# Placement of the index and key staging for the gather ring in a two-layer relational GNN kernel with residual and layer norm

A Trainium2 kernel in raw Bass, reviewed for correctness before it was run.

## The reference

~~~python
import numpy as np
import jax
import jax.numpy as jnp
def _softmax(x, axis=-1):
    return jax.nn.softmax(x, axis=axis)
def _gelu(x):
    return jax.nn.gelu(x, approximate=True)
def _silu(x):
    return jax.nn.silu(x)
def _sigmoid(x):
    return jax.nn.sigmoid(x)
def _layernorm(x, axis=-1, eps=1e-05):
    m = jnp.mean(x, axis=axis, keepdims=True)
    v = jnp.var(x, axis=axis, keepdims=True)
    return (x - m) / jnp.sqrt(v + eps)
def _scatter_add(tgt, idx, src, axis=0):
    return tgt.at[idx].add(src)
def _segment_sum(src, seg, n):
    return jax.ops.segment_sum(src, seg, n)
kernel_name = 'mk_gnn_resnorm_d1_gnn_r8_d672a9'
def setup_inputs(seed: int=0):
    np.random.seed(seed)
    _w = jnp.asarray
    def _rec_inputs():
        import jax
        import jax.numpy as jnp
        _gk = jax.random.key(seed)
        x = -8.776e-05 + 1 * jax.random.normal(jax.random.fold_in(_gk, 1), (2500, 256), jnp.float32)
        src = jax.random.randint(jax.random.fold_in(_gk, 2), (80000,), 0, 2500, jnp.int32)
        dst = jnp.minimum((2500 * jax.random.uniform(jax.random.fold_in(_gk, 3), (80000,)) ** 2.0).astype(jnp.int32), 19999)
        _o = jnp.argsort(dst, stable=True)
        src = src[_o]
        dst = dst[_o]
        edge_type_8 = jax.random.randint(jax.random.fold_in(_gk, 12), (80000,), 0, 8, jnp.int32)
        return (x, src, dst, edge_type_8)
    x, src, dst, edge_type_8 = _rec_inputs()
    def _L0_gnn_setup():
        import jax, jax.numpy as jnp
        import numpy as np
        N_NODES = 2500
        N_EDGES = 40000
        D = 256
        R = 8
        def _xavier(key, shape):
            fan_in, fan_out = (shape[-2], shape[-1])
            bound = float(np.sqrt(6.0 / (fan_in + fan_out)))
            return jax.random.uniform(key, shape, jnp.float32, -bound, bound)
        def _rgcn_layer(x, W, self_w, b, src, dst, edge_type, num_nodes):
            xW = jnp.einsum('ni,rio->rno', x, W)
            msg = xW[edge_type, src]
            agg = jax.ops.segment_sum(msg, dst, num_segments=num_nodes)
            return agg + x @ self_w + b
        key = jax.random.key(seed)
        ks = jax.random.split(key, 10)
        x = jax.random.normal(ks[0], (N_NODES, D), jnp.float32)
        edge_index = jax.random.randint(ks[1], (2, N_EDGES), 0, N_NODES)
        edge_type = jax.random.randint(ks[2], (N_EDGES,), 0, R)
        W1 = _xavier(ks[3], (R, D, D))
        self_w1 = _xavier(ks[4], (D, D))
        b1 = jnp.zeros((D,), jnp.float32)
        W2 = _xavier(ks[5], (R, D, D))
        self_w2 = _xavier(ks[6], (D, D))
        b2 = jnp.zeros((D,), jnp.float32)
        return {'x': x, 'W1': W1, 'self_w1': self_w1, 'b1': b1, 'W2': W2, 'self_w2': self_w2, 'b2': b2, 'edge_index': edge_index, 'edge_type': edge_type}
    _L0_gnn_all = _L0_gnn_setup()
    _L0_gnn_in = {k: v for k, v in _L0_gnn_all.items() if k in ('W1', 'self_w1', 'b1', 'W2', 'self_w2', 'b2')}
    del _L0_gnn_all
    return {'x': x, 'src': src, 'dst': dst, 'edge_type_8': edge_type_8, 'L0_gnn_W1': _L0_gnn_in['W1'], 'L0_gnn_self_w1': _L0_gnn_in['self_w1'], 'L0_gnn_b1': _L0_gnn_in['b1'], 'L0_gnn_W2': _L0_gnn_in['W2'], 'L0_gnn_self_w2': _L0_gnn_in['self_w2'], 'L0_gnn_b2': _L0_gnn_in['b2']}
def reference(x, src, dst, edge_type_8, L0_gnn_W1, L0_gnn_self_w1, L0_gnn_b1, L0_gnn_W2, L0_gnn_self_w2, L0_gnn_b2):
    import jax
    import jax.numpy as jnp
    def _L0_gnn_ref(x, W1, self_w1, b1, W2, self_w2, b2, edge_index, edge_type):
        import jax, jax.numpy as jnp
        import numpy as np
        N_NODES = 2500
        N_EDGES = 40000
        D = 256
        R = 8
        def _xavier(key, shape):
            fan_in, fan_out = (shape[-2], shape[-1])
            bound = float(np.sqrt(6.0 / (fan_in + fan_out)))
            return jax.random.uniform(key, shape, jnp.float32, -bound, bound)
        def _rgcn_layer(x, W, self_w, b, src, dst, edge_type, num_nodes):
            xW = jnp.einsum('ni,rio->rno', x, W)
            msg = xW[edge_type, src]
            agg = jax.ops.segment_sum(msg, dst, num_segments=num_nodes)
            return agg + x @ self_w + b
        src, dst = (edge_index[0], edge_index[1])
        h = _rgcn_layer(x, W1, self_w1, b1, src, dst, edge_type, N_NODES)
        h = jax.nn.relu(h)
        out = _rgcn_layer(h, W2, self_w2, b2, src, dst, edge_type, N_NODES)
        return out
    edge_index = jnp.stack([src, dst])
    x = _layernorm(x + _L0_gnn_ref(x, L0_gnn_W1, L0_gnn_self_w1, L0_gnn_b1, L0_gnn_W2, L0_gnn_self_w2, L0_gnn_b2, edge_index, edge_type_8), axis=-1)
    return x
_drawn_inputs = setup_inputs
def setup_inputs(seed=0):
    import zlib
    import numpy as np
    out = dict(_drawn_inputs(seed))
    spreads = {'L0_gnn_b1': (0.0, 0.37), 'L0_gnn_b2': (0.0, 0.8)}
    factors = {}
    for name, (base, spread) in spreads.items():
        noise = np.random.default_rng([zlib.crc32(name.encode()), seed]).standard_normal(out[name].shape)
        drawn = base * np.exp(spread * noise) if base else spread * noise
        out[name] = jnp.asarray(drawn.astype(out[name].dtype))
    for name, factor in factors.items():
        out[name] = (out[name] * factor).astype(out[name].dtype)
    return out
~~~

## The kernel before

This version failed with a data race:

~~~text
RaceCondition: Single-core race (core 0)
WRITE(src_now) without proper synchronization with prior op READ(src_now) that updates landed10 to 16, but this WRITE only waited on landed10 >= 0.
Prior Instruction I-267 :  PL DMACopy out=[dt.float32@rows_set+2560:[[3072, 128], [1, 256]]] in=[dt.float32@in_x_dram_set:[[256, 2500], [1, 256]], dt.uint32@src_now_set+10:[[24, 128], [1, 1]], R[Pool_last_index_265]] queue=qPoolDynamic mode=Copy oob_is_err=True cce_op=AluOpType.bypass single_packet=False ant_dge_precooked=False  update:S[landed10]+=16
Current Instruction I-2063 : DVE TensorCopy out=[dt.uint32@src_now_set:[[24, 128], [1, 12]]] in=[dt.uint16@src_col_set:R[DVE_tmp_2068][[636, 128], [1, 12]]]  update:S[staged]++1
~~~

~~~python
from contextlib import ExitStack
import concourse.bass as bass
from concourse import mybir
F32 = mybir.dt.float32
I32 = mybir.dt.int32
U32 = mybir.dt.uint32
ALU = mybir.AluOpType
ACT = mybir.ActivationFunctionType
AX = mybir.AxisListType
def gnn_resnorm(nc, x, src, dst, edge_type, w1, self_w1, b1, w2, self_w2, b2, out):
    N, D = x.shape
    E = src.shape[0]
    R = w1.shape[0]
    P = 128
    HALVES = D // P
    TILES = E // P
    SPAN = P // R
    COLS = SPAN * R
    NODES = 125
    NT = N // NODES
    NC = NODES * R
    LP = 125
    LT = TILES // LP
    RING = 12
    BODY = 2 * RING
    LOOPS = TILES // BODY
    REST = TILES - LOOPS * BODY
    LISTED = TILES - REST + RING
    OH = 4
    PIECES = 6
    MARGIN = 6
    EPS = 1e-5
    ACC = (N + SPAN) * R
    assert HALVES == 2 and TILES * P == E and NT * NODES == N and LP * LT == TILES
    assert REST == 1 and COLS == P and RING // 2 == PIECES
    with ExitStack() as ctx:
        def sb(name, shape, dt):
            return ctx.enter_context(nc.sbuf_tensor(name, shape, dt))
        def ps(name, shape, dt=F32):
            return ctx.enter_context(nc.psum_tensor(name, shape, dt))
        def sem(name):
            return ctx.enter_context(nc.semaphore(name))
        sums = sb("sums", [P, HALVES, ACC], F32)
        weights = sb("weights", [P, R + 1, HALVES, D], F32)
        rows = sb("rows", [P, RING, D], F32)
        onehot = sb("onehot", [P, OH, COLS], F32)
        packed = sb("packed", [P, HALVES, R, NODES], F32)
        own = sb("own", [NODES, D], F32)
        own_t = sb("own_t", [P, HALVES, NODES], F32)
        result = sb("result", [NODES, D], F32)
        src_col = sb("src_col", [P, LISTED], mybir.dt.uint16)
        key_col = sb("key_col", [P, LISTED], mybir.dt.uint16)
        src_now = sb("src_now", [P, 2, RING], U32)
        key_now = sb("key_now", [P, 2, RING], F32)
        ident = sb("ident", [P, P], F32)
        offset_row = sb("offset_row", [1, TILES + 7], I32)
        bias = sb("bias", [1, D], F32)
        ones = sb("ones", [1, P], F32)
        zero = sb("zero", [P, 1], F32)
        scalars_row = sb("scalars_row", [1, 32], I32)
        shift = sb("shift", [P, 1], F32)
        row_sum = sb("row_sum", [NODES, NT], F32)
        neg_mean = sb("neg_mean", [NODES, NT], F32)
        square_sum = sb("square_sum", [NODES, NT], F32)
        spread = sb("spread", [NODES, NT], F32)
        src_list = rows[0:LP, 0:5, :].rearrange("p a b -> p (a b)")[:, 0:LT * P].bitcast(I32)
        dst_list = rows[0:LP, 3:6, :].rearrange("p a b -> p (a b)")[:, 0:LT * P].bitcast(I32)
        typ_list = rows[0:LP, 6:9, :].rearrange("p a b -> p (a b)")[:, 0:LT * P].bitcast(I32)
        src_f = rows[0:LP, 9:12, :].rearrange("p a b -> p (a b)")[:, 0:LT * P]
        scratch = packed.rearrange("p a b c -> p (a b c)")
        key_f = scratch[0:LP, 0:LT * P]
        least = scratch[0:LP, 640:645]
        most = scratch[0:LP, 648:653]
        offset_f = scratch[0:LP, 656:661].bitcast(I32)
        width = scratch[0:LP, 664:669]
        widest = scratch[0:LP, 672:673]
        limit = scratch[0:NT, 680:681]
        last_f = scratch[0:NT, 681:682]
        offsets_nt = own.rearrange("p a -> p a")
        tile_no = scratch[0:NT, 704:704 + TILES]
        offsets_nt = scratch[0:NT, 1332:1332 + TILES].bitcast(I32)
        reach = rows[0:NT, 0:3, :].rearrange("p a b -> p (a b)")[:, 0:TILES]
        iota_sb = result[0:1, 0:1]
        banks = [ps(f"bank{i}", [P, 512]) for i in range(OH + 4)]
        product = [banks[i][:, 0:D].rearrange("p (h c) -> p h c", h=HALVES) for i in range(OH)]
        ps_out = banks[OH][0:NODES, 0:D]
        ps_own = banks[OH + 1][:, 0:HALVES * NODES].rearrange("p (h c) -> p h c", h=HALVES)
        ps_iota = banks[OH + 2][:, 0:COLS]
        ps_widest = banks[OH + 3][0:1, 0:LP]
        ps_last = banks[OH][0:1, 0:NT]
        hidden = nc.dram_tensor("hidden", (N, D), F32).ap()
        offset_dram = nc.dram_tensor("offset_dram", (1, TILES), I32).ap()
        s_lists = sem("s_lists")
        s_small = sem("s_small")
        s_const = sem("s_const")
        s_prep = sem("s_prep")
        s_prep_mm = sem("s_prep_mm")
        s_prep_out = sem("s_prep_out")
        s_off_st = sem("s_off_st")
        s_off_ld = sem("s_off_ld")
        s_last = sem("s_last")
        s_tables = sem("s_tables")
        s_tables_end = sem("s_tables_end")
        s_scalars = sem("s_scalars")
        s_iota = sem("s_iota")
        s_iota_ps = sem("s_iota_ps")
        s_zero = sem("s_zero")
        s_reach = sem("s_reach")
        cleared_here = sem("cleared_here")
        staged = sem("staged")
        keyed = sem("keyed")
        landed = [sem(f"landed{j}") for j in range(RING)]
        hot = sem("hot")
        multiplied = sem("multiplied")
        added = sem("added")
        weights_in = sem("weights_in")
        own_in = sem("own_in")
        own_turned = sem("own_turned")
        own_t_ready = sem("own_t_ready")
        packed_ready = sem("packed_ready")
        cleared = sem("cleared")
        transformed = sem("transformed")
        result_ready = sem("result_ready")
        hidden_out = sem("hidden_out")
        stat = sem("stat")
        x_staged = sem("x_staged")
        x_landed = sem("x_landed")
        x_hot = sem("x_hot")
        x_multiplied = sem("x_multiplied")
        x_dve = sem("x_dve")
        s_var = sem("s_var")
        s_sd = sem("s_sd")
        s_rstd = sem("s_rstd")
        s_norm_a = sem("s_norm_a")
        s_norm_v = sem("s_norm_v")
        s_out = sem("s_out")
        block = ctx.enter_context(nc.Block())
        LAST, PASSES = 0, NT
        M0, A0 = RING, OH
        def rows_before(layer, j):
            return layer * (LOOPS * 2 + (1 if j < REST else 0)) * 16
        @block.sync
        def _(sp):
            sp.dma_start(dst_list, dst.rearrange("(p e) -> p e", p=LP)).then_inc(s_lists, 16)
            sp.dma_start(src_list, src.rearrange("(p e) -> p e", p=LP)).then_inc(s_lists, 16)
            sp.dma_start(typ_list, edge_type.rearrange("(p e) -> p e", p=LP)).then_inc(s_lists, 16)
            sp.wait_ge(s_prep, 2)
            sp.dma_start(offset_dram.rearrange("a (p t) -> (a p) t", p=LP), offset_f).then_inc(s_off_st, 16)
            sp.wait_ge(s_off_st, 16)
            sp.dma_start(offset_row[:, 0:TILES], offset_dram).then_inc(s_off_ld, 16)
            sp.dma_start(offsets_nt, offset_dram.broadcast_to((NT, TILES))).then_inc(s_off_ld, 16)
            for layer, (w, sw, b, table) in enumerate(((w1, self_w1, b1, x), (w2, self_w2, b2, hidden))):
                if layer:
                    sp.wait_ge(transformed, layer * NT)
                for r in range(R):
                    sp.dma_start(weights[:, r, :, :], w[r].rearrange("(h p) o -> p h o", p=P)).then_inc(weights_in, 16)
                sp.dma_start(weights[:, R, :, :], sw.rearrange("(h p) o -> p h o", p=P)).then_inc(weights_in, 16)
                sp.dma_start(bias[:, :], b.rearrange("(a o) -> a o", a=1)).then_inc(weights_in, 16)
                if layer:
                    sp.wait_ge(hidden_out, 16 * NT)
                with sp.Fori(0, NT) as n:
                    sp.wait_ge(transformed, n + layer * NT)
                    sp.dma_start(own[:, :], table[bass.ds(n * NODES, NODES), :]).then_inc(own_in, 16)
                    if layer == 0:
                        sp.wait_ge(result_ready, n + 1)
                        sp.dma_start(hidden[bass.ds(n * NODES, NODES), :], result[:, :]).then_inc(hidden_out, 16)
            normal = sums[:, 0, 0:N * R].rearrange("p (n c) -> p n c", n=NT)[:, :, 0:D]
            out_v = out.rearrange("(n p) d -> p n d", p=NODES)
            cut = NODES // 16 * 16
            for half, done in ((0, s_norm_v), (1, s_norm_a)):
                sp.wait_ge(done, NT // 2)
                a, z = half * NT // 2, (half + 1) * NT // 2
                sp.dma_start(out_v[0:cut, a:z, :], normal[0:cut, a:z, :]).then_inc(s_out, 16)
                sp.dma_start(out_v[cut:NODES, a:z, :], normal[cut:NODES, a:z, :]).then_inc(s_out, 16)
            sp.wait_ge(s_out, 64)
        @block.gpsimd
        def _(pool):
            pool.memset(ident[:, :], 0.0).then_inc(s_const, 1)
            pool.wait_ge(s_const, 1)
            pool.affine_select(out=ident[:, :], in_=ident[:, :], compare_op=ALU.not_equal, fill=1.0,
                               base=0, pattern=[[-1, P]], channel_multiplier=1).then_inc(s_const, 1)
            pool.iota(onehot[:, 0, :], [[1, COLS]], base=0, channel_multiplier=0,
                      allow_small_or_imprecise_dtypes=True).then_inc(s_iota, 1)
            pool.iota(tile_no, [[1, TILES]], base=1, channel_multiplier=0,
                      allow_small_or_imprecise_dtypes=True).then_inc(s_last, 1)
            pool.iota(limit, [[1, 1]], base=NC, channel_multiplier=NC,
                      allow_small_or_imprecise_dtypes=True).then_inc(s_last, 1)
            def gather(table, buf, index):
                return pool.indirect_dma_start(out=rows[:, buf, :], out_offset=None, in_=table,
                                               in_offset=bass.IndirectOffsetOnAxis(ap=index, axis=0))
            pool.wait_ge(s_scalars, 2)
            passes = pool.value_load(scalars_row[0:1, PASSES:PASSES + 1], min_val=0, max_val=N // SPAN + 1)
            need = pool.alloc_register("need")
            for layer, table in enumerate((x, hidden)):
                if layer:
                    pool.wait_ge(hidden_out, 16 * NT)
                with pool.If(passes > 0):
                    with pool.Fori(0, passes):
                        with pool.Fori(0, TILES):
                            pool.wait_ge(x_staged, 1)
                            pool.sem_clear(x_staged)
                            gather(table, 0, src_now[:, 0, 0:1]).then_inc(x_landed, 16)
                with pool.Fori(0, LOOPS) as c:
                    for j in range(BODY):
                        if j % RING == 0:
                            pool.wait_ge(staged, 2 * c + (layer * (2 * LOOPS + 1) + j // RING + 1))
                        pool.reg_mov(need, BODY * c + (M0 + layer * TILES + j - RING + 1))
                        pool.wait_ge(s_scalars, 2)
                        pool.wait_ge(multiplied, need)
                        gather(table, j % RING, src_now[:, j // RING, j % RING:j % RING + 1]).then_inc(landed[j % RING], 16)
                pool.wait_ge(staged, (layer + 1) * (2 * LOOPS + 1))
                pool.wait_ge(multiplied, M0 + layer * TILES + TILES - RING)
                gather(table, 0, src_now[:, 0, 0:1]).then_inc(landed[0], 16)
        @block.tensor
        def _(pe):
            pe.nop().then_inc(multiplied, M0)
            pe.wait_ge(s_const, 2)
            for k, lst in enumerate((key_f, src_f)):
                pe.wait_ge(s_prep, 3 + k)
                for i in range(LT):
                    g = LT * k + i
                    if g >= OH:
                        pe.wait_ge(s_tables, g - OH + 1)
                    pe.transpose(banks[g % OH][:, 0:LP], lst[:, i * P:(i + 1) * P],
                                 ident[0:LP, 0:LP]).then_inc(s_prep_mm, 1)
            pe.wait_ge(s_prep, 5)
            pe.transpose(ps_widest, widest, ident[0:LP, 0:LP]).then_inc(s_prep_mm, 1)
            pe.wait_ge(s_prep, 7)
            pe.transpose(ps_last, last_f, ident[0:NT, 0:NT]).then_inc(s_prep_mm, 1)
            pe.wait_ge(s_scalars, 2)
            passes = pe.value_load(scalars_row[0:1, PASSES:PASSES + 1], min_val=0, max_val=N // SPAN + 1)
            node = pe.alloc_register("node")
            last = pe.alloc_register("last")
            def piece(layer, k):
                n = pe.snap(node, min_val=0, max_val=NT - 1)
                if k == 0:
                    if layer == 0:
                        pe.wait_ge(weights_in, 16 * (R + 2))
                    else:
                        pe.wait_ge(weights_in, 32 * (R + 2))
                    pe.wait_ge(own_in, 16 * n + 16 * (layer * NT + 1))
                    for h in range(HALVES):
                        mm = pe.transpose(ps_own[:, h, :], own[:, h * P:(h + 1) * P], ident[0:NODES, 0:NODES])
                    mm.then_inc(own_turned, 1)
                    pe.wait_ge(result_ready, n + layer * NT)
                    pe.matmul(ps_out[:, :], ones[0:1, 0:NODES], bias[:, :], start=True, stop=False)
                    pe.wait_ge(packed_ready, n + (layer * NT + 1))
                parts = [(h, r) for r in range(R) for h in range(HALVES)]
                cuts = [0, 1, 4, 7, 10, 13, 16]
                for h, r in parts[cuts[k]:cuts[k + 1]]:
                    pe.matmul(ps_out[:, :], packed[:, h, r, :], weights[:, r, h, :], start=False, stop=False)
                if k == PIECES - 1:
                    if layer:
                        pe.matmul(ps_out[:, :], ident[0:NODES, 0:NODES], own[:, :], start=False, stop=False)
                    pe.wait_ge(own_t_ready, n + (layer * NT + 1))
                    for h in range(HALVES):
                        mm = pe.matmul(ps_out[:, :], own_t[:, h, :], weights[:, R, h, :],
                                       start=False, stop=(h == HALVES - 1))
                    mm.then_inc(transformed, 1)
            def multiply(layer, t, buf, oh, hot_need, landed_need, added_need):
                pe.wait_ge(hot, hot_need)
                pe.wait_ge(landed[buf], landed_need)
                pe.wait_ge(added, added_need)
                for h in range(HALVES):
                    mm = pe.matmul(product[oh][:, h, :], rows[:, buf, h * P:(h + 1) * P], onehot[:, oh, :],
                                   start=True, stop=True)
                mm.then_inc(multiplied, 1)
            for layer in range(2):
                with pe.If(passes > 0):
                    with pe.Fori(0, passes):
                        with pe.Fori(0, TILES):
                            pe.wait_ge(x_hot, 1)
                            pe.sem_clear(x_hot)
                            pe.wait_ge(x_landed, 16)
                            pe.sem_clear(x_landed)
                            for h in range(HALVES):
                                mm = pe.matmul(product[0][:, h, :], rows[:, 0, h * P:(h + 1) * P],
                                               onehot[:, 0, :], start=True, stop=True)
                            mm.then_inc(x_multiplied, 1)
                pe.reg_mov(node, 0)
                pe.reg_load(last, scalars_row[0:1, LAST:LAST + 1])
                with pe.Fori(0, LOOPS) as c:
                    for j in range(BODY):
                        t0 = layer * TILES + j
                        multiply(layer, None, j % RING, j % OH,
                                 BODY * c + (t0 + 1),
                                 32 * c + (rows_before(layer, j % RING) + 16 * (j // RING + 1)),
                                 BODY * c + (A0 + t0 + 1 - OH))
                        if j % 2 == 1:
                            q, k = j // RING, (j % RING) // 2
                            done = BODY * c + RING * q
                            with pe.If(pe.snap(last, min_val=0, max_val=TILES) + MARGIN <= done):
                                piece(layer, k)
                                if k == PIECES - 1:
                                    pe.reg_add(node, node, 1)
                                    pe.reg_load(last, scalars_row[0:1, bass.ds(pe.snap(node, min_val=0, max_val=NT - 1), 1)])
                multiply(layer, None, 0, (LOOPS * BODY) % OH, (layer + 1) * TILES,
                         rows_before(layer + 1, 0), A0 + (layer + 1) * TILES - OH)
                with pe.Fori(pe.snap(node, min_val=0, max_val=NT - 1), NT) as m:
                    pe.reg_mov(node, m)
                    for k in range(PIECES):
                        piece(layer, k)
        @block.scalar
        def _(act):
            act.wait_ge(s_zero, 1)
            act.activation(sums[:, 0, :], zero[:, 0:1].broadcast_to((P, ACC)), ACT.Copy).then_inc(cleared, 1)
            act.wait_ge(s_scalars, 2)
            need = act.alloc_register("need")
            for layer in range(2):
                with act.Fori(0, NT) as n:
                    final = act.value_load(scalars_row[0:1, bass.ds(n, 1)], min_val=0, max_val=TILES)
                    act.reg_mov(need, final + (A0 + layer * TILES))
                    act.wait_ge(s_scalars, 2)
                    act.wait_ge(added, need)
                    act.wait_ge(transformed, n + layer * NT)
                    act.activation(packed[:, :, :, :],
                                   sums[:, :, bass.ds(n * NC, NC)].rearrange("p h (m r) -> p h r m", r=R),
                                   ACT.Copy).then_inc(packed_ready, 1)
                    if layer == 0:
                        act.reg_mov(need, n + 1)
                        act.wait_ge(s_scalars, 2)
                        act.wait_ge(packed_ready, need)
                        act.activation(sums[:, :, bass.ds(n * NC, NC)],
                                       zero[:, None, 0:1].broadcast_to((P, HALVES, NC)), ACT.Copy).then_inc(cleared, 1)
                    act.wait_ge(own_turned, n + (layer * NT + 1))
                    act.activation(own_t[:, :, :], ps_own[:, :, :], ACT.Copy).then_inc(own_t_ready, 1)
                    act.reg_mov(need, n + (layer * NT + 1))
                    act.wait_ge(s_scalars, 2)
                    act.wait_ge(transformed, need)
                    if layer == 0:
                        act.wait_ge(hidden_out, 16 * n)
                        act.activation(result[:, :], ps_out[:, :], ACT.Relu).then_inc(result_ready, 1)
                    else:
                        act.activation(sums[0:NODES, 0, bass.ds(n * NC, D)], ps_out[:, :], ACT.Identity,
                                       accum_out=row_sum[:, bass.ds(n, 1)]).then_inc(stat, 1)
                        act.reg_mov(need, 2 * n + 1)
                        act.wait_ge(s_scalars, 2)
                        act.wait_ge(stat, need)
                        act.activation(neg_mean[:, bass.ds(n, 1)], row_sum[:, bass.ds(n, 1)], ACT.Copy,
                                       scale=-1.0 / D).then_inc(stat, 1)
                        act.reg_mov(need, 2 * n + 2)
                        act.wait_ge(s_scalars, 2)
                        act.wait_ge(stat, need)
                        act.activation(result[:, :], ps_out[:, :], ACT.Square, bias=neg_mean[:, bass.ds(n, 1)],
                                       accum_out=square_sum[:, bass.ds(n, 1)]).then_inc(result_ready, 1)
            act.wait_ge(s_var, 1)
            act.activation(spread[:, :], spread[:, :], ACT.Sqrt).then_inc(s_sd, 1)
            act.wait_ge(s_rstd, 2)
            for n in range(NT // 2, NT):
                y = sums[0:NODES, 0, n * NC:n * NC + D]
                act.activation(y, y, ACT.Identity, bias=row_sum[:, n:n + 1],
                               scale=spread[:, n:n + 1]).then_inc(s_norm_a, 1)
        @block.vector
        def _(dve):
            dve.memset(zero[:, :], 0.0).then_inc(s_zero, 1)
            dve.memset(ones[:, :], 1.0).then_inc(added, A0)
            dve.memset(src_col[:, TILES:LISTED], 0).then_inc(s_tables_end, 1)
            dve.memset(key_col[:, TILES:LISTED], 0).then_inc(s_tables_end, 1)
            dve.wait_ge(s_lists, 48)
            lists = dst_list.rearrange("p (t e) -> p t e", t=LT)
            dve.tensor_reduce(least, lists, AX.X, ALU.min).then_inc(s_prep, 1)
            dve.wait_ge(s_prep, 1)
            dve.tensor_scalar(offset_f, least, float(R), None, ALU.mult).then_inc(s_prep, 1)
            for i in range(LT):
                e = slice(i * P, (i + 1) * P)
                op = dve.tensor_scalar(key_f[:, e], dst_list[:, e], least[:, i:i + 1], float(R), ALU.subtract, ALU.mult)
            op.then_inc(s_prep_out, 1)
            dve.wait_ge(s_prep_out, 1)
            dve.tensor_tensor(key_f, key_f, typ_list, ALU.add).then_inc(s_prep, 1)
            dve.tensor_copy(src_f, src_list).then_inc(s_prep, 1)
            dve.tensor_reduce(most, lists, AX.X, ALU.max).then_inc(s_prep_out, 1)
            dve.wait_ge(s_prep_out, 2)
            dve.tensor_tensor(width, most, least, ALU.subtract).then_inc(s_prep_out, 1)
            dve.wait_ge(s_prep_out, 3)
            dve.tensor_reduce(widest, width, AX.X, ALU.max).then_inc(s_prep, 1)
            for k, table in enumerate((key_col, src_col)):
                cols = table[:, 0:TILES].rearrange("p (q i) -> p i q", i=LT)
                for i in range(LT):
                    g = LT * k + i
                    dve.wait_ge(s_prep_mm, g + 1)
                    dve.tensor_copy(cols[:, i, :], banks[g % OH][:, 0:LP]).then_inc(s_tables, 1)
            dve.wait_ge(s_iota, 1)
            dve.tensor_copy(ps_iota[:, :], onehot[:, 0, :]).then_inc(s_iota_ps, 1)
            dve.wait_ge(s_prep_mm, 2 * LT + 1)
            dve.tensor_reduce(scalars_row[0:1, PASSES + 1:PASSES + 2], ps_widest, AX.X,
                              ALU.max).then_inc(s_prep, 1)
            dve.wait_ge(s_prep, 6)
            dve.tensor_scalar(scalars_row[0:1, PASSES:PASSES + 1], scalars_row[0:1, PASSES + 1:PASSES + 2],
                              SPAN.bit_length() - 1, None, ALU.logical_shift_right).then_inc(s_scalars, 1)
            dve.wait_ge(s_off_ld, 32)
            dve.wait_ge(s_last, 2)
            dve.scalar_tensor_tensor(out=reach, in0=offsets_nt, scalar=limit, in1=tile_no,
                                     op0=ALU.is_lt, op1=ALU.mult).then_inc(s_reach, 1)
            dve.wait_ge(s_reach, 1)
            dve.tensor_reduce(last_f, reach, AX.X, ALU.max).then_inc(s_prep, 1)
            dve.wait_ge(s_prep_mm, 2 * LT + 2)
            dve.tensor_copy(scalars_row[0:1, LAST:LAST + NT], ps_last).then_inc(s_scalars, 1)
            dve.memset(sums[:, 1, :], 0.0).then_inc(cleared_here, 1)
            dve.wait_ge(s_tables, 2 * LT)
            dve.wait_ge(s_tables_end, 2)
            dve.wait_ge(s_iota_ps, 1)
            dve.wait_ge(s_scalars, 2)
            passes = dve.value_load(scalars_row[0:1, PASSES:PASSES + 1], min_val=0, max_val=N // SPAN + 1)
            def stage(column, buf):
                dve.tensor_copy(src_now[:, buf, :], src_col[:, bass.ds(column, RING)]).then_inc(staged, 1)
                dve.tensor_copy(key_now[:, buf, :], key_col[:, bass.ds(column, RING)]).then_inc(keyed, 1)
            def make_onehot(oh, key):
                return dve.tensor_scalar(onehot[:, oh, :], ps_iota[:, :], key, None, ALU.is_equal)
            def add(product_buf, offset):
                part = sums[:, :, bass.ds(offset, COLS)]
                return dve.tensor_tensor(part, part, product[product_buf][:, :, :], ALU.add)
            at = dve.alloc_register("at")
            offs = [dve.alloc_register(f"offset{j}") for j in range(BODY)]
            for layer in range(2):
                T0 = layer * TILES
                dve.wait_ge(cleared_here, 1)
                dve.wait_ge(cleared, 1 if layer == 0 else 1 + NT)
                with dve.If(passes > 0):
                    dve.memset(shift[:, :], 0.0).then_inc(x_dve, 1)
                    dve.wait_ge(x_dve, 1)
                    dve.sem_clear(x_dve)
                    with dve.Fori(0, passes) as p:
                        dve.tensor_scalar(shift[:, :], shift[:, :], float(COLS), None, ALU.add).then_inc(x_dve, 1)
                        dve.wait_ge(x_dve, 1)
                        dve.sem_clear(x_dve)
                        with dve.Fori(0, TILES) as t:
                            dve.tensor_copy(src_now[:, 0, 0:1], src_col[:, bass.ds(t, 1)]).then_inc(x_staged, 1)
                            dve.tensor_copy(key_now[:, 0, 0:1], key_col[:, bass.ds(t, 1)]).then_inc(x_dve, 1)
                            dve.wait_ge(x_dve, 1)
                            dve.sem_clear(x_dve)
                            dve.tensor_scalar(onehot[:, 0, :], ps_iota[:, :], shift[:, 0:1], key_now[:, 0, 0:1],
                                              ALU.add, ALU.is_equal).then_inc(x_hot, 1)
                            base = dve.value_load(offset_row[0:1, bass.ds(t, 1)], min_val=0, max_val=N * R)
                            dve.reg_alu(at, dve.to_reg(base + (p + 1) * COLS), N * R, ALU.min)
                            dve.wait_ge(x_multiplied, 1)
                            dve.sem_clear(x_multiplied)
                            add(0, dve.snap(at, min_val=0, max_val=N * R)).then_inc(x_dve, 1)
                            dve.wait_ge(x_dve, 1)
                            dve.sem_clear(x_dve)
                stage(0, 0)
                with dve.Fori(0, LOOPS) as c:
                    dve.reg_load(offs, offset_row[0:1, bass.ds(c * BODY, BODY)])
                    for j in range(BODY + 2):
                        if j < BODY:
                            if j == 0:
                                stage(c * BODY + RING, 1)
                            if j == RING:
                                stage(c * BODY + BODY, 0)
                            if j % RING == 0:
                                dve.wait_ge(keyed, 2 * c + (layer * (2 * LOOPS + 1) + j // RING + 1))
                            dve.wait_ge(multiplied, BODY * c + (M0 + T0 + j - OH + 1))
                            make_onehot(j % OH, key_now[:, j // RING, j % RING:j % RING + 1]).then_inc(hot, 1)
                        if j >= 2:
                            i = j - 2
                            dve.wait_ge(multiplied, BODY * c + (M0 + T0 + i + 1))
                            dve.wait_ge(added, BODY * c + (A0 + T0 + i))
                            add(i % OH, dve.snap(offs[i], min_val=0, max_val=N * R)).then_inc(added, 1)
                dve.wait_ge(keyed, (layer + 1) * (2 * LOOPS + 1))
                make_onehot((TILES - 1) % OH, key_now[:, 0, 0:1]).then_inc(hot, 1)
                last_offset = dve.value_load(offset_row[0:1, TILES - 1:TILES], min_val=0, max_val=N * R)
                dve.wait_ge(multiplied, M0 + T0 + TILES)
                dve.wait_ge(added, A0 + T0 + TILES - 1)
                add((TILES - 1) % OH, last_offset).then_inc(added, 1)
            dve.wait_ge(result_ready, 2 * NT)
            dve.tensor_scalar(spread[:, :], square_sum[:, :], 1.0 / D, EPS, ALU.mult, ALU.add).then_inc(s_var, 1)
            dve.wait_ge(s_sd, 1)
            dve.reciprocal(spread[:, :], spread[:, :]).then_inc(s_rstd, 1)
            dve.wait_ge(s_rstd, 1)
            dve.tensor_tensor(row_sum[:, :], neg_mean[:, :], spread[:, :], ALU.mult).then_inc(s_rstd, 1)
            for n in range(NT // 2):
                y = sums[0:NODES, 0, n * NC:n * NC + D]
                dve.tensor_scalar(y, y, neg_mean[:, n:n + 1], spread[:, n:n + 1], ALU.add,
                                  ALU.mult).then_inc(s_norm_v, 1)
_INS = ['x', 'src', 'dst', 'edge_type_8', 'L0_gnn_W1', 'L0_gnn_self_w1', 'L0_gnn_b1', 'L0_gnn_W2', 'L0_gnn_self_w2', 'L0_gnn_b2']
def kernel(**inputs):
    import numpy as _np
    import concourse.bacc as _bacc
    from concourse import mybir as _mybir
    from concourse.bass_utils import run_bass_kernel_spmd as _run
    nc = _bacc.Bacc("TRN2", target_bir_lowering=False, num_devices=1)
    arrays, args = {}, []
    for name in _INS:
        a = _np.ascontiguousarray(inputs[name])
        arrays[f"in_{name}_dram"] = a
        args.append(nc.dram_tensor(f"in_{name}_dram", a.shape, _mybir.dt.from_np(a.dtype), kind="ExternalInput").ap())
    args.append(nc.dram_tensor("out_dram", tuple(inputs['x'].shape), _mybir.dt.float32, kind="ExternalOutput").ap())
    gnn_resnorm(nc, *args)
    r = _run(nc, [arrays], core_ids=[0])
    return r.results[0]["out_dram"]
~~~

## The change

The kernel gathers source rows tile by tile through a 12-slot ring, scatters them into per-(node, relation) sums with one-hot matmuls, and applies relation weights, self weight and bias for two layers, followed by a residual and a layer norm. Indices and keys for twelve tiles at a time are staged into one of two halves of `src_now` and `key_now`. The change stages the next contents of half 0 after the add of tile 11 of the body rather than before tile 12's one-hot. By then the twelve gathers that read the old indices have been consumed by matmuls.

~~~diff
--- before.py
+++ after.py
@@ -443,10 +443,8 @@
                     for j in range(BODY + 2):
                         if j < BODY:
                             if j == 0:
                                 stage(c * BODY + RING, 1)
-                            if j == RING:
-                                stage(c * BODY + BODY, 0)
                             if j % RING == 0:
                                 dve.wait_ge(keyed, 2 * c + (layer * (2 * LOOPS + 1) + j // RING + 1))
                             dve.wait_ge(multiplied, BODY * c + (M0 + T0 + j - OH + 1))
                             make_onehot(j % OH, key_now[:, j // RING, j % RING:j % RING + 1]).then_inc(hot, 1)
@@ -454,8 +452,10 @@
                             i = j - 2
                             dve.wait_ge(multiplied, BODY * c + (M0 + T0 + i + 1))
                             dve.wait_ge(added, BODY * c + (A0 + T0 + i))
                             add(i % OH, dve.snap(offs[i], min_val=0, max_val=N * R)).then_inc(added, 1)
+                            if i == RING - 1:
+                                stage(c * BODY + BODY, 0)
                 dve.wait_ge(keyed, (layer + 1) * (2 * LOOPS + 1))
                 make_onehot((TILES - 1) % OH, key_now[:, 0, 0:1]).then_inc(hot, 1)
                 last_offset = dve.value_load(offset_row[0:1, TILES - 1:TILES], min_val=0, max_val=N * R)
                 dve.wait_ge(multiplied, M0 + T0 + TILES)
~~~

## The check

The check is the build for the chip, then a run in the instruction-level simulator with its race detector on. The run must end, and the outputs must be finite and agree with the reference within bounds. The ways it can end:

A. it passes
B. a data race: two accesses to the same memory (SBUF, PSUM or DRAM) that nothing orders, a PSUM bank conflict among them
C. a semaphore race: a wait that different increments can meet, or an increment or clear that is not ordered with a wait and can change what the wait sees
D. deadlock or hang: instructions wait on each other for ever, whether the build finds the cycle, the simulator stops, or the run times out
E. NaN or inf turns up in an output or on the way
F. wrong values: finite, but they differ from the reference by more than the check allows
G. a read of memory that was never written or still holds another tile's data, or an access out of bounds
H. the build refuses the kernel: no space, an operand or instruction that the hardware rules do not allow, or a check of the builder such as low-precision accumulation
I. the chip stops the program with an error

## The review, before the run

Constants: TILES 625, RING 12, BODY 24, LOOPS 26, REST 1, OH 4, NT 20, M0 12, A0 4.

**src_now half 0.** DVE writes it and twelve Pool gathers read it. Before the change, the last wait ahead of the write was the add of i=9, which proves ten multiplies. That left gathers 10 and 11 open, which matches the report on landed10. The write now follows `if i == RING - 1`, whose add waited for `M0 + T0 + 12` plus `BODY * c`. PE waits `landed[buf]` before each multiply, so all twelve gathers have landed. Safe.

**src_now half 1.** It is written at j=0, after the previous body's add of i=23 proved 24 multiplies. Safe. `stage(0, 0)` of layer 1 follows the wait `M0 + T0 + TILES`. Safe.

**key_now.** One-hots 12 and 13 read half 1. The readers of half 0 are ordered through hot, PE and multiplied. Safe.

**Counts.** staged and keyed reach 1 + 2·26 = 53 per layer. Pool wants 2c+1 and 2c+2, then 2c+3 in the next trip, and the tail wants 53. The last stage reads columns 624:636, and LISTED is 636.

**Deadlock.** The moved stage needs tile 11 multiplied. Tile 11 needs indices staged one half earlier and hot 12, issued at j=11. Gather 12 needs the j=0 stage and tile 0 of the body multiplied, not the moved stage. There is no cycle. The `piece` calls in the main loop wait on adds at least six tiles behind, those of the closing loop on adds up to the last tile, and both need only multiplies already issued.

**Layer seam.** Layer 0's tail and layer 1's tile 0 share ring slot 0, onehot 0 and product 0. Pool's `wait_ge(hidden_out, 16 * NT)`, DVE's final multiplied wait and packed_ready for node group 19 order them. landed[0] reaches 53·16, then 106·16, as `rows_before` says.

**sums.** `LAST` counts every tile whose offset is below the group's limit, so later adds do not touch a group being packed, cleared or overwritten. DVE waits for cleared 21 before layer 1.

**PSUM.** ps_out is guarded by result_ready and transformed, ps_own by own_t_ready, and products by multiplied and added. The bias matmul opens the group with `start=True`. No other group shares that bank meanwhile.

**own, result, weights.** Reloads wait on transformed. hidden_out keeps one store in flight. weights_in waits for 160, then 320, which is every DMA issued.

**Extra passes.** A tile spans about 8 nodes where edges are sparsest, so width >> 4 should be 0 and that branch is skipped.

**Norm.** Mean, squares, sqrt, reciprocal and both halves of the normalisation are separated by stat, s_var, s_sd and s_rstd. The algebra is right.

**Residual: the least trusted place.** The reference normalises `x + _L0_gnn_ref(x, ...)`. Layer 1 adds its residual by `pe.matmul(ps_out[:, :], ident[0:NODES, 0:NODES], own[:, :], ...)`. `own` is loaded once per group from `table`, and the layer-1 tuple is `(w2, self_w2, b2, hidden)`. So `own` holds h, which is right for the self weight but wrong for the skip. x is read only in layer 0, and hidden is a plain Relu of that layer without x. The kernel therefore normalises h + GNN rather than x + GNN.

Size of the error, for a node with 16 incoming edges:
- The layer-2 sum has a standard deviation of roughly 18, from h² near 17 per source plus the coherent mean of h.
- h − x has a per-row deviation near 2.6.
- After normalisation that is about 0.14 per element against a unit output. At 100 edges it is still about 0.07.

This is a finite, systematic error, far above fp32 rounding. The earlier run stopped in its first trip, before any layer-1 result existed, so it says nothing in this line's favour.

Chances: A 8%, B 7%, C 2%, D 3%, E 1%, F 76%, G 1%, H 1%, I 1%.

Forecast: F.

## The result

The version gave wrong values.

~~~text
output 0 (2500, 256): relative error 1.161e-01 (under 2e-2 is asked for); farthest at (1698, 213): 0.19459499418735504 for -0.7179674506187439
~~~

## The repair

A later version passed the same check. Against the failing version:

~~~diff
--- before.py
+++ after.py
@@ -76,11 +76,9 @@
         widest = scratch[0:LP, 672:673]
         limit = scratch[0:NT, 680:681]
         last_f = scratch[0:NT, 681:682]
-        offsets_nt = own.rearrange("p a -> p a")
         tile_no = scratch[0:NT, 704:704 + TILES]
         offsets_nt = scratch[0:NT, 1332:1332 + TILES].bitcast(I32)
         reach = rows[0:NT, 0:3, :].rearrange("p a b -> p (a b)")[:, 0:TILES]
-        iota_sb = result[0:1, 0:1]
         banks = [ps(f"bank{i}", [P, 512]) for i in range(OH + 4)]
         product = [banks[i][:, 0:D].rearrange("p (h c) -> p h c", h=HALVES) for i in range(OH)]
         ps_out = banks[OH][0:NODES, 0:D]
@@ -115,6 +113,7 @@
         added = sem("added")
         weights_in = sem("weights_in")
         own_in = sem("own_in")
+        residual_in = sem("residual_in")
         own_turned = sem("own_turned")
         own_t_ready = sem("own_t_ready")
         packed_ready = sem("packed_ready")
@@ -161,6 +160,8 @@
                 with sp.Fori(0, NT) as n:
                     sp.wait_ge(transformed, n + layer * NT)
                     sp.dma_start(own[:, :], table[bass.ds(n * NODES, NODES), :]).then_inc(own_in, 16)
+                    if layer == 1:
+                        sp.dma_start(result[:, :], x[bass.ds(n * NODES, NODES), :]).then_inc(residual_in, 16)
                     if layer == 0:
                         sp.wait_ge(result_ready, n + 1)
                         sp.dma_start(hidden[bass.ds(n * NODES, NODES), :], result[:, :]).then_inc(hidden_out, 16)
@@ -251,7 +252,8 @@
                     pe.matmul(ps_out[:, :], packed[:, h, r, :], weights[:, r, h, :], start=False, stop=False)
                 if k == PIECES - 1:
                     if layer:
-                        pe.matmul(ps_out[:, :], ident[0:NODES, 0:NODES], own[:, :], start=False, stop=False)
+                        pe.wait_ge(residual_in, 16 * n + 16)
+                        pe.matmul(ps_out[:, :], ident[0:NODES, 0:NODES], result[:, :], start=False, stop=False)
                     pe.wait_ge(own_t_ready, n + (layer * NT + 1))
                     for h in range(HALVES):
                         mm = pe.matmul(ps_out[:, :], own_t[:, h, :], weights[:, R, h, :],
@@ -341,7 +343,7 @@
                         act.reg_mov(need, 2 * n + 2)
                         act.wait_ge(s_scalars, 2)
                         act.wait_ge(stat, need)
-                        act.activation(result[:, :], ps_out[:, :], ACT.Square, bias=neg_mean[:, bass.ds(n, 1)],
+                        act.activation(ps_out[:, :], ps_out[:, :], ACT.Square, bias=neg_mean[:, bass.ds(n, 1)],
                                        accum_out=square_sum[:, bass.ds(n, 1)]).then_inc(result_ready, 1)
             act.wait_ge(s_var, 1)
             act.activation(spread[:, :], spread[:, :], ACT.Sqrt).then_inc(s_sd, 1)
~~~

## Which parts matter

Each of these was run through the same check:

- the repair without its part at lines 79 to 79 (from `offsets_nt = own.rearrange("p a -> p a")`) of the failing version: passed the check
- the repair without its part at lines 83 to 83 (from `iota_sb = result[0:1, 0:1]`) of the failing version: passed the check
- the repair without its part at lines 164 to 164 (from `if layer == 0:`) of the failing version: deadlocked ("DeadlockException: Deadlock detected! / simulate(): machine quiescent with 9 timeline(s) still parked — deadlock: /   core 0 I-1545: parked on DeviceAcquire { device: Engine { engine: PE, component: WAIT_STAGE }, role: OTHER, parts: DeviceParts { mask: 65535, mode: 0 } }")
- the repair without its part at lines 254 to 254 (from `pe.matmul(ps_out[:, :], ident[0:NODES, 0:NODES], own[:, :], start=Fals`) of the failing version: failed with a data race ("RaceCondition: Single-core race (core 0) / WRITE(result) without proper synchronization with prior op WRITE(result) that updates residual_in to 16, but this WRITE only waited on residual_in >= 0. Both are SDMA packets (numbered per (queue, engine) ring, over the whole run, in the order their producers registered them): prior is packets on HWDGE queue of SP (qSPDynamicHW) engines 0,1,2,3,4 (#67 on engine 0); current is packets on HWDGE queue of SP (qSPDynamicHW) engines 0,1,2,3,4 (#69 on engine 0): same ring (engine 0), but no packet from #67 up to (not i")
- the repair without its part at lines 344 to 344 (from `act.activation(result[:, :], ps_out[:, :], ACT.Square, bias=neg_mean[:`) of the failing version: failed with a data race ("RaceCondition: Single-core race (core 0) / WRITE(result) without proper synchronization with prior op WRITE(result) that updates residual_in to 32, but this WRITE only waited on residual_in >= 16. The prior op is SDMA packets on HWDGE queue of SP (qSPDynamicHW) engines 0,1,2,3,4 (#69 on engine 0). / Prior Instruction I-116 :  SP DMACopy out=[dt.float32@result_set:[[256, 125], [1, 256]], R64[SP_bcreg0_lo:SP_bcreg0_hi]] in=[dt.float32@in_x_dram_set:R[SP_tmp_113][[256, 125], [1, 256]], R64[SP_bcreg0_lo:SP_bcreg0_hi]] queue=qSPDynamicHW mode=Copy oob_is_err=")
- only the part of the repair at lines 79 to 79 (from `offsets_nt = own.rearrange("p a -> p a")`) of the failing version: gave wrong values, as before

## Why

**The fault.** The reference normalises `x + _L0_gnn_ref(x, ...)`. The kernel adds its skip term in layer 1 with `pe.matmul(ps_out[:, :], ident[0:NODES, 0:NODES], own[:, :], start=False, stop=False)`. An identity matmul adds `own` unchanged, so the question is what `own` holds.

SP fills it with `sp.dma_start(own[:, :], table[bass.ds(n * NODES, NODES), :])`. The layer-1 tuple is `(w2, self_w2, b2, hidden)`, so `table` is `hidden`. That tensor holds the layer-0 output after `ACT.Relu`. `own` is therefore h, which is right for `own_t` and the self weight but wrong for the skip. The kernel normalises h + GNN(x) in place of x + GNN(x). Nothing later brings x back.

**The size.** The review put the deviation of h − x at about 2.6 against a row deviation of about 18 for 16 edges. That gives about 0.14 after normalisation, and about 0.07 at 100 edges. The tool reports 1.161e-01, inside that range. At node 1698 the drawn `dst` distribution gives about 80000 · 0.5 / √(1698 · 2500) ≈ 19 edges, so the farthest element lies in a sparsely connected row. A gap of 0.91 there is about 17 before normalisation, which the upper tail of h can reach.

**The staging change** is not the cause. The run went on to the comparison, and no race was reported.

**What the repair does.**
- SP loads x for the group into `result`, which layer 0 is done with once `hidden_out` has reached `16 * NT`; each later load waits on `transformed`, which follows PE's read of the previous one. It counts the load on the new `residual_in`.
- PE waits for `16 * n + 16` and uses `result[:, :]` as the identity matmul's moving operand. This is the cure.
- The `ACT.Square` output moves from `result` to `ps_out`. Only its `accum_out` is used later. PE's next group waits on `result_ready` before it starts over in `ps_out`.

**What the part runs show.**
- Without the load, the simulated run deadlocked; the instruction printed is parked on PE's wait stage. In code order PE's `residual_in` wait comes before the matmul, and the only instruction that would raise the semaphore is absent.
- Without the PE part, nobody waits on `residual_in`. The next trip's load into `result` then races with the first: `residual_in to 16, but this WRITE only waited on residual_in >= 0`.
- Without the Square part, the load that takes `residual_in` to 32 (n = 1) waits in its trip only for `transformed`. ACT's Square of n = 0 also follows `transformed`, and through PE it stands behind only 16. Two unordered writers of `result` remain. The current instruction is cut off in the printed message, so naming it is inference.
- The two deleted aliases, `offsets_nt = own.rearrange("p a -> p a")` and `iota_sb = result[0:1, 0:1]`, do not matter. The repair passed without either deletion, and the first deletion alone gave wrong values as before.

**What stays open.** No run swaps the operand alone: the repair without the load, without the PE part or without the Square part stopped on a deadlock or a race before any comparison. The operand is named by elimination: no other part of the repair changes a value that reaches the output. The `residual_in` declaration was not run separately.

## On a chip

The fault would do the same harm on a chip: the instructions, correctly ordered, compute the layer norm of h plus the GNN output, so the results would be finite and wrong. This rests on the kernel's code; no chip run is shown.

## The review in hindsight

The review was right, in cause and in letter. The deciding step was to take the reference's last computation, `x + _L0_gnn_ref(x, ...)`, and trace the skip operand back: identity matmul, then `own`, then `table`, then the layer-1 tuple ending in `hidden`. It then turned the mismatch into a number, 0.07 to 0.14, which the reported 0.116 meets.

It also did not stop at the lines of the diff. The staging move was checked with counts and found sound, as the run bore out, and the fault lay in a line the change never touched. It noted that the earlier version's race had ended the run before any layer-1 result existed, so that run had not compared the residual with the reference.

No real flaw shows. The 7% for a data race was spare caution after the counts had closed that question.

## What to carry to other kernels

When a change cures a race that stopped the run early, code behind that point was not compared with the reference in that run, so check its arithmetic as new. For every residual, trace the skip operand back to the tensor that was loaded; in a layer loop that rebinds its table, a buffer right for the self weight can hold the wrong tensor for the skip. When a buffer takes on a second role, look for its other writers: here the repair raced until the unused Square output was moved out of `result`.
